# A change to a kernel

A Trainium2 kernel in raw Bass. Each change is traced through the code before it is run; then its result is given, and at the end why.

## The inputs

From the reference program:

~~~python
kernel_name = 'mk_gnn_preln_d4_gnn_r32_5a32ae'
~~~

The reference program's inputs, by name, type and shape:

~~~text
x: float32 [3125, 256]
src: int32 [50000]
dst: int32 [50000]
edge_attr_64: float32 [50000, 64]
edge_weight: float32 [50000]
L0_gnn_W_l1: float32 [256, 256]
L0_gnn_b1: float32 [256]
L0_gnn_W_r1: float32 [256, 256]
L0_gnn_W_l2: float32 [256, 256]
L0_gnn_b2: float32 [256]
L0_gnn_W_r2: float32 [256, 256]
L1_gnn_W: float32 [256, 256]
L1_gnn_b: float32 [256]
L2_gnn_W_message: float32 [320, 256]
L2_gnn_mlp_W0: float32 [256, 256]
L2_gnn_mlp_b0: float32 [256]
L2_gnn_mlp_W1: float32 [256, 256]
L2_gnn_mlp_b1: float32 [256]
L2_gnn_mlp_W2: float32 [256, 256]
L2_gnn_mlp_b2: float32 [256]
L2_gnn_ln_aggr_scale: float32 [256]
L2_gnn_ln_aggr_bias: float32 [256]
L2_gnn_ln_out_scale: float32 [256]
L2_gnn_ln_out_bias: float32 [256]
L3_gnn_W_self: float32 [256, 256]
L3_gnn_W_neigh: float32 [256, 256]
~~~

## The kernel

This version passes the check below. Parts that the changes do not touch are left out, as marked.

~~~python
from contextlib import ExitStack
import numpy as np
import concourse.bass as bass
from concourse import mybir
from concourse.alu_op_type import AluOpType as ALU
F32, F16, BF16, I32 = mybir.dt.float32, mybir.dt.float16, mybir.dt.bfloat16, mybir.dt.int32
ACT = mybir.ActivationFunctionType
AX = mybir.AxisListType
P = 128
N, D, E, DE = 3125, 256, 50000, 64
NT = -(-N // P)
NR = N - (NT - 1) * P
# ... lines 13 to 15 left out
G = 16
PER = P // G
NG = NT * PER
GW = NT * G
# ... lines 20 to 30 left out
NPAIR = NT // 2
# ... lines 32 to 34 left out
CR = 2
# ... lines 36 to 47 left out
def build(nc, x, src, dst, edge_attr, edge_weight, w, out):
    ctx = ExitStack()
    with ctx:
        def sb(name, shape, dt):
            return ctx.enter_context(nc.sbuf_tensor(name, shape, dt))
        def sem(name):
            return ctx.enter_context(nc.semaphore(name))
# ... lines 55 to 76 left out
        stage_w = [region(o_z1 + b * BLKF, BLKF).rearrange("p (t s) -> p t s", s=GW) for b in range(2)]
# ... lines 78 to 83 left out
        front = sb("front", [P, max(6 * NCOL, NCOL + 18 * D)], F32)
        col = front[:, 0:6 * NCOL].rearrange("p (a t) -> p a t", a=6)
        C_T, C_S, C_Q, C_W0, C_W1, C_W2 = range(6)
        e_partw, e_hotw = EC * 3 * DE // 2, EC * P // 2
        e_buf = sb("e_buf", [P, e_partw + e_hotw], F32)
        e_part = e_buf[:, 0:e_partw].bitcast(BF16).rearrange("p (t a f) -> p t a f", a=3, f=DE)
# ... lines 90 to 92 left out
        late = {}
        at = NCOL
        for name, width in (("W_gcn", 2 * D), ("W_msg", 2 * D), ("W_maxk", 4 * D), ("mlp0", 2 * D), ("mlp1", 2 * D),
                            ("mlp2", 2 * D), ("W_edge", D), ("b_gcn", D), ("s_out", D), ("b_out", D)):
            late[name] = front[:, at:at + width]
            at += width
        def wk(ap, n):
            return ap.rearrange("p (k n) -> p k n", n=n)
        W_early = sb("W_early", [P, 2, 2, 2 * D], F32)
        b_early = sb("b_early", [P, 2, D], F32)
        mlp_col = sb("mlp_col", [P, 5, 2], F32)
        ident = sb("ident", [P, P], F32)
        iota1 = sb("iota1", [P, GW], F16)
        off_g = sb("off_g", [P, NG], F32)
        off_n = sb("off_n", [P, NT], F32)
        w_col = sb("w_col", [P, 2, 3], F32)
        e_raw = sb("e_raw", [P, EC, DE], F32)
        e_key = sb("e_key", [P, EC], F32)
        e_sum = sb("e_sum", [P, DE], F32)
        nidx = sb("nidx", [P, 4], F32)
        zeros = sb("zeros", [P, P], BF16)
        ones_row = sb("ones_row", [1, P], F32)
        work = sb("work", [P, 13, D], F32)
        stage_c = [work[:, :, :].rearrange("p a d -> p (a d)")[
            :, b * BLKF // 2:(b + 1) * BLKF // 2].bitcast(F16).rearrange("p (t s) -> p t s", s=GW) for b in range(2)]
        hrow = [work[:, b, :] for b in range(2)]
        hT = [work[:, 2 + b, :] for b in range(2)]
        urow = work[:, 9, :]
        YT, keep1, orow = (work[:, k, :] for k in (1, 3, 4))
        GT = [work[:, 5 + k, :] for k in range(4)]
# ... lines 123 to 129 stand in the diff
        bn_o, mv_o, sd_o, rs_o = small[:, 24:30], small[:, 30:32], small[:, 13:14], small[:, 14:15]
        scale_f = sb("scale", [P, 3, 14], F32)
        scale_i = scale_f[:, :, :].bitcast(I32)
        (conv_scale, conv_back), (top_scale, top_back), (msg_scale, msg_back) = (
            (scale_f[:, k, 8:9], scale_f[:, k, 9:10]) for k in range(3))
        rdeg_conv = sb("rdeg_conv", [P, NT], F32)
        rdeg = sb("rdeg", [P, NT], F32)
        stat = sb("stat", [P, 2, EB], F32)
        scan = work[0:1, 4:8, :].rearrange("o (a b) d -> o a (b d)", a=2)
        tab_f = sb("tab_f", [P, 20, 2], F32)
        tab = sb("tab", [1, 6 * P], I32)
        ea_now = sb("ea_now", [P, P], F32)
        eaT = sb("eaT", [DE, P], F32)
        ps = ctx.enter_context(nc.psum_tensor("ps", [P, 8, 512], F32))
        agg = [ps[:, b, :] for b in range(2)]
        tp = [ps[:, 2 + b, 0:D] for b in range(2)]
        mmo = [ps[:, 4 + b, :] for b in range(2)]
        back_ps, tv, mlp_ps, edge_t = ps[:, 3, 0:D], ps[:, 5, 0:D], ps[:, 6, 0:D], ps[:, 7, 0:P]
        conv_t, conv_ps = ps[:, 6, 0:D], ps[:, 7, 0:D]
        own_t, own_ps = ps[:, 4, 0:D], ps[:, 5, 0:D]
        e_ps = ps[:, 6, 0:3 * DE]
# ... lines 151 to 159 left out
        s_hotQ = sem("q_ready")
        s_hotP = sem("weighted_s_of_pool_ready")
        s_restS = sem("rest_s_ready")
        s_restQ = sem("rest_q_ready")
# ... lines 164 to 174 left out
        s_used = sem("onehots_used")
        s_taken = sem("built_blocks_taken")
        s_store_c = [sem(f"count_block_stored{b}") for b in range(2)]
# ... lines 178 to 181 left out
        s_wlate = sem("late_weights_loaded")
# ... lines 183 to 196 left out
        s_z0 = sem("first_part_ready")
        s_zD = sem("rows_of_dve_ready")
# ... lines 199 to 216 left out
        s_tbfree = sem("mlp_rows_read")
        s_varI = sem("inner_variance_ready")
        s_stdI = sem("inner_deviation_ready")
        s_varO = sem("outer_variance_ready")
        s_stdO = sem("outer_deviation_ready")
        s_ean = sem("edge_sums_at_hand")
        s_eat = sem("edge_sums_transposed")
        s_eac = sem("edge_transpose_copied")
        s_done = sem("rows_final")
        s_out = sem("output_stored")
        block = ctx.enter_context(nc.Block())
        def wait(e, s, v):
            if not isinstance(v, int):
                e.wait_ge(s, e.snap(v))
            elif v > 0:
                e.wait_ge(s, v)
        def long_loop(e, count):
            return nc.Fori(0, count, engines=[e.engine], hint_back_edge=True)
        def staggered(e, phase, body):
            g0 = NT * phase
            for n in range(2):
                body(n, g0 + n, (g0 + n) % 2, n // 2, True, n > 0, False)
            with e.Fori(0, (NT - 3) // 2) as j:
# ... lines 240 to 243 left out
        def pipelined(e, depth, body):
            q0 = NT * (PH_INTER - 1)
            for n in range(depth):
                body(n, (q0 + n) // 2, (q0 + n) % 2)
            with e.Fori(0, (NT - depth) // 2) as j:
                for c in range(2):
                    k = q0 + depth + c
                    body(j * 2 + (depth + c), j + k // 2, k % 2)
            for n in range(depth + (NT - depth) // 2 * 2, NT + depth):
                body(n, (q0 + n) // 2, (q0 + n) % 2)
        def within(n, back):
            return not isinstance(n, int) or 0 <= n - back < NT
# ... lines 256 to 266 left out
        def tiles(e, phase, body, first=0, peel=0):
            k0 = NT * phase + first
            pairs = (NT - first) // 2 - peel
            with e.Fori(0, pairs) as j:
                for c in range(2):
                    body(j * 2 + (first + c), j * 2 + (k0 + c), j + (k0 + c) // 2, (k0 + c) % 2)
            for n in range(first + 2 * pairs, NT):
                g = NT * phase + n
                body(n, g, g // 2, g % 2)
# ... lines 276 to 285 left out
        def edge_chunks(e, kind, c, chunk):
            first, final = (nc.values_load_multi_w_load_instructions(
# ... lines 288 to 297 left out
        def next_set(par, part):
            at = par * SETS + part * P
            return ring[:, at:at + P]
# ... lines 301 to 305 left out
        def q_next(par):
            at = Q_AT + 2 * HW + par * GW
            return ring[:, at:at + GW]
# ... lines 309 to 331 left out
        def _(sp):
# ... lines 333 to 349 left out
            for i, (l, r, b) in enumerate((("W_l1", "W_r1", "b1"), ("W_l2", "W_r2", "b2"))):
                for h, name in enumerate((l, r)):
                    sp.dma_start(W_early[:, i, :, h * D:(h + 1) * D],
                                 w["L0_gnn_" + name].rearrange("(k p) n -> p k n", p=P)).then_inc(s_w, 16)
                sp.dma_start(b_early[:, i, :], w["L0_gnn_" + b].rearrange("(o n) -> o n", o=1).broadcast_to([P, D])
                             ).then_inc(s_w, 16)
            for i, name in enumerate(("mlp_b0", "mlp_b1", "mlp_b2", "ln_aggr_scale", "ln_aggr_bias")):
# ... lines 357 to 360 left out
            def pad_edges(c):
                if not isinstance(c, int):
# ... lines 363 to 373 left out
            def store(c, par):
                pad_edges(c)
                wait(sp, s_taken, c * PER + (PER + CR))
                sp.dma_start(cnt_dram[bass.ds(c * P, P), :].rearrange("(t d) (g s) -> (d g) t s", d=H, g=SG),
                             stage_c[par].rearrange("p t (h s) -> p (t h) s", s=HW)).then_inc(s_store_c[par], 16)
                sp.dma_start(wgt_dram[bass.ds(c * P, P), :].rearrange("(t d) (g s) -> (d g) t s", d=H, g=SG),
                             stage_w[par].rearrange("p t (h s) -> p (t h) s", s=HW)).then_inc(s_store_w[par], 16)
            with sp.Fori(0, NPAIR) as j:
# ... lines 382 to 386 left out
            def keep(n, h, par):
                wait(sp, s_blk[par], h * 16 + 16)
                sp.sem_inc(s_made, 1)
                dst = turned_dram[n] if isinstance(n, int) else \
# ... lines 391 to 393 left out
            for b in range(2):
                sp.wait_ge(s_store_c[b], 16 * NPAIR)
                load_turned(b, b)
# ... lines 397 to 418 stand in the diff
                sp.dma_start(ea_dram[bass.ds(n * P, P), :], e_sum[:, :]).then_inc(s_store_e, 16)
            for i in range(5):
                def load(n, q, h, par, i=i):
                    wait(sp, s_agg, q + 1)
                    if i == 2:
# ... lines 424 to 430 left out
                        if not (isinstance(n, int) and n == 0):
                            store_edges(n - 1)
                    elif i > 0:
                        f = turned_dram[n] if isinstance(n, int) else \
# ... lines 435 to 441 left out
                    if i == 3:
                        wait(sp, s_eat, n)
                        sp.dma_start(ea_now[:, 0:DE], ea_dram[bass.ds(n * P, P), :]).then_inc(s_ean, 16)
# ... lines 445 to 457 stand in the diff
                    for b in range(2):
# ... lines 459 to 461 left out
                elif i == 2:
                    load(0, NT * i, None, 0)
                    tiles(sp, i, load, first=1)
                else:
                    tiles(sp, i, load)
# ... lines 467 to 469 left out
            def store_out(n, g, h, par):
                wait(sp, s_done, n + 1)
                sp.dma_start(out[bass.ds(n * P, P), :], node(X, n)).then_inc(s_out, 16)
            with sp.Fori(0, NT - 1) as n:
                store_out(n, 0, 0, 0)
            sp.wait_ge(s_done, NT)
            sp.dma_start(out[(NT - 1) * P:N, :], X[0:NR, NT - 1, :]).then_inc(s_out, 16)
            sp.wait_ge(s_out, 16 * NT)
        @block.gpsimd
        def _(pool):
# ... lines 480 to 488 left out
            pool.iota(iota1[:, :], pattern=[[1, GW]], base=1, channel_multiplier=0,
                      allow_small_or_imprecise_dtypes=True).then_inc(s_const, 1)
            pool.iota(off_g[:, :], pattern=[[GW, NG]], base=0, channel_multiplier=0,
# ... lines 492 to 500 left out
            pool.memset(eps_inner, LN_EPS_INTER).then_inc(s_const, 1)
            pool.memset(ones_row[:, :], 1.0).then_inc(s_const, 1)
            pool.memset(ring[:, REST_AT + (SLOTS - 1) * SETS:REST_AT + SLOTS * SETS], 0.0)
            pool.memset(col[:, :, 0:1], 0.0).then_inc(s_const, 1)
            pool.memset(ZH[0].rearrange("p (n k) -> p n k", k=ZW)[:, :, 2 * D:2 * D + 2], 1.0).then_inc(s_ones, 1)
            pool.wait_ge(s_rs, 1)
            chain(pool.tensor_scalar(h_all, rs_all, H_SCALE, None, ALU.mult))
            pool.tensor_tensor(shift_all, nmean_all, h_all, ALU.mult).then_inc(s_rs, 1)
            pool.wait_ge(s_prep, PREP_STEPS)
            pool.wait_ge(s_prep_pe, PE_TABLES + 2)
            def second(n):
                wait(pool, s_z0, n + 1 + CR)
# ... lines 513 to 515 left out
            def weigh_pair(c, i, v):
# ... lines 517 to 522 left out
                for k in range(3):
                    m = pool.tensor_scalar(next_set(par, k + 1), next_set(par, 0), w[:, k:k + 1], 1.0,
                                           ALU.mult, ALU.mult)
                m.then_inc(s_hotP, 1)
# ... lines 527 to 536 left out
            with pool.Fori(0, NT) as n:
                mlp_sums(n)
        @block.scalar
        def _(act):
            act.sem_inc(s_hT, CR + NT)
            act.sem_inc(s_z0, CR)
            act.sem_inc(s_zD, CR)
            act.sem_inc(s_taken, CR)
            def take(c, par, t):
                wait(act, s_used, (c * PER + t) * 2 + 6)
                act.activation(stage_c[par][:, t, :], cnt_ps[t % 2][:, 0:GW], ACT.Copy)
                act.activation(stage_w[par][:, t, :], wgt_ps[t % 2][:, 0:GW], ACT.Copy).then_inc(s_taken, 1)
            def weigh_pair(c, i, v):
                n, par = c * PER + i, i % 2
                k_reg = step_of[mybir.EngineType.Activation]
                with act.Fori(high_of(act, v), end_of(act, v)) as t:
                    k = act.snap(k_reg, min_val=0, max_val=1 << 20)
                    wait(act, s_restS, k + 1)
                    act.activation(rest_set(i, 2), rest_set(i, 0), ACT.Copy, scale=one(col[:, C_W1, :], t))
                    act.activation(rest_set(i, 3), rest_set(i, 0), ACT.Copy,
                                   scale=one(col[:, C_W2, :], t)).then_inc(s_restA, 1)
                    act.reg_add(k_reg, k_reg, 1)
            def first_rows(n):
# ... lines 560 to 564 left out
                act.activation(own_row, node(X, n), ACT.Relu, bias=one(shift_all, n),
                               scale=one(h_all, n)).then_inc(s_zD, 1)
            def first_part(n):
                wait(act, s_zD, n + 1 + CR)
                act.activation(span(ZH[0], n * ZW, D), own_row, ACT.Copy).then_inc(s_z0, 1)
            def own_copy(n):
                wait(act, s_ownT, n + 1)
                act.activation(ownT, own_t, ACT.Copy, scale=1.0 / H_SCALE).then_inc(s_ownC, 1)
            def own_take(n):
                wait(act, s_ownM, n + 1)
                act.activation(node(R_, n), own_ps, ACT.Copy).then_inc(s_own, 1)
            def chunk(c, half, par):
                packed = pairs_of(act, mybir.EngineType.Activation, c, "rest")
                for i in range(PER):
                    weigh_pair(c, i, packed[i])
                    if i == 1:
                        wait(act, s_store_c[par], half * 16)
# ... lines 582 to 601 left out
            act.activation(nmean_all, row_sum, ACT.Copy, scale=-1.0 / D).then_inc(s_mean, 1)
# ... lines 603 to 608 left out
            act.activation(sd_all, sq_all, ACT.Sqrt, bias=eps_outer, scale=1.0 / D).then_inc(s_std, 1)
# ... lines 610 to 620 left out
            def copy_transpose(g, par):
                wait(act, s_tp, g + 1 + CR)
                wait(act, s_mm, g - 1 + CR)
                act.activation(hT[par], tp[par], ACT.Relu).then_inc(s_hT, 1)
            def first_z(n, g, par, z, scale=1.0):
                wait(act, s_mm, g + 1 + CR)
                act.activation(span(z, n * ZW, D), mmo[par][:, 0:D], ACT.Copy, scale=scale).then_inc(s_z0, 1)
            def row_phase(phase, z, ln, ahead=None):
                g0 = NT * phase
                if ahead:
                    ahead(0)
                    ahead(1)
                deviation(ln)
                copy_transpose(g0, g0 % 2)
                def body(n, g, h, par):
                    if ahead and not (isinstance(n, int) and n == NT - 1):
                        ahead(n + 1)
# ... lines 638 to 640 left out
                tiles(act, phase, body, first=1, peel=1 if ahead else 0)
                z(NT - 1, g0 + NT - 1, (g0 + NT - 1) % 2)
            def copy_conv(n):
                wait(act, s_moT, n + 1)
                wait(act, s_conv, n)
                act.activation(mean_T, conv_t, ACT.Copy, scale=1.0 / H_SCALE).then_inc(s_moC, 1)
            def sage1(n, g, par, half, at0, at1, at2):
# ... lines 648 to 652 left out
                if isinstance(n, int) and n == 1:
# ... lines 654 to 657 left out
            def whole_z(n, g, par):
                wait(act, s_mm, g + 1 + CR)
                act.activation(span(ZFULL[0], n * D, D), mmo[par][:, 0:D], ACT.Copy).then_inc(s_z0, 1)
# ... lines 661 to 663 left out
            def cast_edges(k, t):
                wait(act, s_eraw, k * 16 + 16)
                wait(act, s_eused, k)
                act.activation(e_part[:, :, 0, :], e_raw[:, :, :], ACT.Copy).then_inc(s_epart, 1)
                wait(act, s_erest, k + 1)
                act.activation(e_part[:, :, 1, :], e_raw[:, :, :], ACT.Copy).then_inc(s_epart, 1)
            row_phase(PH_GCN, lambda n, g, par: first_z(n, g, par, ZH[1], msg_scale), NT + 1,
                      ahead=lambda n: edge_chunks(act, mybir.EngineType.Activation, n, cast_edges))
            g0 = NT * PH_INTER
            def message_rows(n, par):
                wait(act, s_agg, n + (NT * 3 + 1 + CR))
                wait(act, s_inner, n)
                act.activation(irow, agg[par][:, 0:D], ACT.Relu, scale=msg_back).then_inc(s_aggfree, 1)
            def edge_copy(n):
                wait(act, s_eat, n + 1)
                act.activation(eaT[:, :], edge_t[0:DE, :], ACT.Copy, scale=msg_scale[0:DE, :]).then_inc(s_eac, 1)
            def inner_deviation(n):
                wait(act, s_varI, n + 1)
                act.activation(sd, mv[:, 1:2], ACT.Sqrt, bias=eps_inner).then_inc(s_stdI, 1)
            def outer_deviation(n, k):
                wait(act, s_varO, n * 2 + (k + 1))
                act.activation(sd_o, mv_o[:, 1:2], ACT.Sqrt, bias=(eps_inner, eps_outer)[k]).then_inc(s_stdO, 1)
            def inner_rows(n):
                wait(act, s_tv, n + 1)
                for k in range(2):
                    a = act.activation(GT[0][:, k * P:(k + 1) * P], tv[:, k * P:(k + 1) * P], ACT.Identity,
                                       bias=mlp_col[:, 4, k:k + 1], scale=mlp_col[:, 3, k:k + 1])
# ... lines 691 to 697 left out
            def transpose_out(n):
                wait(act, s_tp, n + (g0 + 1 + CR))
                wait(act, s_mm, n + (g0 + CR))
                act.activation(hT[0], tp[0], ACT.Relu).then_inc(s_hT, 1)
            def take_top(n, par):
                wait(act, s_mm, n + (g0 + 1 + CR))
                if not (isinstance(n, int) and n < 2):
                    wait(act, s_zD, n + (g0 - 1 + CR))
                act.activation(keep[par], mmo[0][:, 0:D], ACT.Copy, scale=top_scale)
                act.activation(node(R_, n), mmo[0][:, D:2 * D], ACT.Copy).then_inc(s_z0, 1)
            def inter(n, h, par):
                if within(n, 1):
                    message_rows(n - 1, 1 - par)
                if within(n, 0):
                    edge_copy(n)
                if within(n, 2):
                    mlp(n - 2, 0)
                if within(n, 1):
                    inner_deviation(n - 1)
                if within(n, 3):
                    outer_deviation(n - 3, 0)
                if within(n, 4):
                    transpose_out(n - 4)
                if within(n, 2):
                    mlp(n - 2, 1)
                if within(n, 3):
                    outer_deviation(n - 3, 1)
                if within(n, 4):
                    take_top(n - 4, par)
                if within(n, 2):
                    mlp(n - 2, 2)
                if within(n, 1):
# ... lines 730 to 732 left out
        def _(dve):
# ... lines 734 to 788 left out
            for nb in range(2):
                o = slice(nb, nb + 1)
                tiles_under(first[:, o], 0, 2 * nb, ALU.is_lt)
# ... lines 792 to 794 left out
            chain(dve.scalar_tensor_tensor(out=f, in0=first, scalar=1.0, in1=last, op0=ALU.add, op1=ALU.min))
# ... lines 796 to 809 left out
            chain(dve.tensor_scalar(e_first, first, float(ET - 1), None, ALU.min))
# ... lines 811 to 827 left out
            def edge_cols(n, into, wide, t, s_Q):
                dve.tensor_scalar(into, iota1[:, 0:wide], one(off_g, n), one(col[:, C_Q, :], t),
                                  ALU.add, ALU.is_equal).then_inc(s_Q, 1)
            def hot_pair(c, i, v, fixed_):
                n, par = c * PER + i, i % 2
                k_reg = step_of[mybir.EngineType.DVE]
                wait(dve, s_used, n * 2 + 1)
                edge_cols(n, q_first(par), HW, high_of(dve, fixed_), s_hotQ)
# ... lines 836 to 841 stand in the diff
                    edge_rows(rest_set(i, 0), t, s_restS)
                    dve.tensor_scalar(rest_set(i, 1), iota1[:, 0:P], one(col[:, C_S, :], t), one(col[:, C_W0, :], t),
                                      ALU.is_equal, ALU.mult)
# ... lines 845 to 851 stand in the diff
                    hot_pair(c, i, packed[i], packed[PER + i])
            chain = drained(dve)
            dve.sem_inc(s_aggfree, CR)
# ... lines 855 to 865 left out
            def hrow_free(g):
                wait(dve, s_tp, g - 1 + CR)
            def second_part(n, g, par, scale):
                wait(dve, s_z0, g + 1 + CR)
                return dve.scalar_tensor_tensor(out=span(ZH[1], n * ZW + D, D), in0=mmo[par][:, 0:D], scalar=scale,
                                                in1=span(ZH[1], n * ZW, D), op0=ALU.mult, op1=ALU.subtract)
            def agg_read(q):
                wait(dve, s_agg, q + 1 + CR)
            def agg_done():
                dve.sem_inc(s_aggfree, 1)
            def sage_post(n, g, par):
                second_part(n, g, par, conv_scale)
                dve.tensor_tensor(node(R_, n), mmo[par][:, D:2 * D], b_early[:, 1, :], ALU.add).then_inc(s_zD, 1)
            def row_phase(phase, pre, post, beside=None, early=None, late_step=None):
                g0 = NT * phase
# ... lines 881 to 886 left out
                def body(n, g, h, par):
                    if late_step and isinstance(n, int) and n == NT - 1:
# ... lines 889 to 893 left out
                tiles(dve, phase, body, first=1, peel=1 if beside or late_step else 0)
# ... lines 895 to 923 left out
            def conv_scales():
# ... lines 925 to 927 left out
                                              in1=bias_c[:, 0:1], op0=ALU.mult, op1=ALU.add))
                step(dve.tensor_tensor(bias_c[:, 0:1], ps[:, 7, 2 * P + 1:2 * P + 2], bias_c[:, 0:1], ALU.mult))
# ... lines 930 to 937 stand in the diff
                a = agg[1 - par]
                chain(dve.tensor_scalar(one(rdeg, n), a[:, D:D + 1], 1.0, None, ALU.max))
                chain(dve.reciprocal(one(rdeg, n), one(rdeg, n)))
                wait(dve, s_moT, n)
# ... lines 942 to 947 stand in the diff
            def sage1(n, g, par, half, at0, at1, at2):
                if isinstance(n, int) and n == 1:
# ... lines 950 to 958 left out
            def pre_sage2(n, g, par):
                agg_read(g - NT)
                hrow_free(g)
                chain(dve.scalar_tensor_tensor(out=urow, in0=agg[1 - par][:, 0:D], scalar=one(rdeg_conv, n),
# ... lines 963 to 966 left out
            def post_sage2(n, g, par):
                wait(dve, s_z0, g + 1 + CR)
                dve.sem_inc(s_zD, 1)
            dve.wait_ge(s_wlate, 16 * 11)
            largest(1, 4, wk(late["W_maxk"], 2 * D)[:, :, 0:D])
            largest(2, 4, wk(late["W_msg"], D))
# ... lines 973 to 981 left out
            def pre_gcn(n, g, par):
                agg_read(g - NT)
                hrow_free(g)
                chain(dve.tensor_tensor(urow, agg[1 - par][:, 0:D], late["b_gcn"], ALU.add))
# ... lines 986 to 988 left out
                dve.tensor_tensor(node(X, n), node(X, n), late["b_out"], ALU.add)
                dve.tensor_scalar(node(R_, n), urow, 0.0, None, ALU.max)
                dve.tensor_copy(hrow[par], urow).then_inc(s_row, 1)
            def post_gcn(n, g, par):
                second_part(n, g, par, msg_scale).then_inc(s_zD, 1)
# ... lines 994 to 1023 left out
            def inter(n, h, par):
# ... lines 1025 to 1033 left out
                if t:
                    wait(dve, s_z0, top + (g0 + 1 + CR))
                    dve.sem_inc(s_made, 1)
                pick(kept)
                if i:
                    wait(dve, s_aggfree, mine + (NT * 3 + 1 + CR))
# ... lines 1040 to 1072 left out
                    dve.scalar_tensor_tensor(out=orow, in0=orow, scalar=mv_o[:, 0:1], in1=late["s_out"],
                                             op0=ALU.subtract, op1=ALU.mult)
# ... lines 1075 to 1091 left out
                if t:
                    dve.tensor_tensor(span(ZH[0], top * ZW + D, D), cand, span(ZH[0], top * ZW, D),
                                      ALU.subtract).then_inc(s_zD, 1)
                if o:
# ... lines 1096 to 1098 left out
                    wait(dve, s_tp, out_ + (g0 + CR))
# ... lines 1100 to 1103 left out
            def last(n, g, h, par):
                agg_read(g - NT)
                chain(dve.scalar_tensor_tensor(out=urow, in0=agg[1 - par][:, 0:D], scalar=one(rdeg, n),
# ... lines 1107 to 1109 left out
            tiles(dve, PH_MAXK, last)
        @block.tensor
        def _(pe):
            pe.sem_inc(s_used, 4)
            pe.sem_inc(s_restused, 2)
            pe.sem_inc(s_tp, CR + NT)
            pe.sem_inc(s_mm, CR + NT)
            pe.sem_inc(s_agg, CR)
# ... lines 1118 to 1122 left out
            for a, from_ in enumerate((part_f[:, 1], part_f[:, 8], part_f[:, 7], rows[:, 2])):
# ... lines 1124 to 1134 left out
            for k, (t, nb) in enumerate(((14, 0), (14, 1), (15, 0), (15, 1), (18, 0), (18, 1))):
# ... lines 1136 to 1140 left out
            def product(bank, wide, rows_, cols, start=False):
                return pe.matmul(bank[:, 0:wide], rows_, cols, start=start, stop=True, skip_group_check=True)
            def build_pair(c, i, v):
                n, par = c * PER + i, i % 2
                counts, weights = cnt_ps[par], wgt_ps[par]
                k_reg = step_of[mybir.EngineType.PE]
                wait(pe, s_taken, n + 1)
                wait(pe, s_hotQ, n * 2 + 1)
                product(counts, HW, rest_set(i - 1, 0), q_first(par), start=True)
# ... lines 1150 to 1155 stand in the diff
                    product(counts, GW, rest_set(i, 0), q_rest(par))
                    product(weights, GW, rest_set(i, 1), q_rest(par))
                    wait(pe, s_restA, k + 1)
# ... lines 1159 to 1170 stand in the diff
                    m = pe.transpose(own_t[:, k * P:(k + 1) * P], own_row[:, k * P:(k + 1) * P], ident[:, :])
                m.then_inc(s_ownT, 1)
# ... lines 1173 to 1181 left out
            with long_loop(pe, NT) as c:
                packed = pairs_of(pe, mybir.EngineType.PE, c, "rest")
                for i in range(PER):
# ... lines 1185 to 1187 left out
                    elif i == 7:
                        own_multiply(c)
            pe.wait_ge(s_taken, NG + CR)
            pe.wait_ge(s_own, NT)
            def transpose_rows(g, par):
                wait(pe, s_row, g + 1)
                wait(pe, s_hT, g - 1 + CR)
# ... lines 1195 to 1197 left out
            def multiply(g, par, W):
                wait(pe, s_hT, g + 1 + CR)
                wait(pe, s_z0, g - 1 + CR)
                wait(pe, s_zD, g - 1 + CR)
# ... lines 1202 to 1206 left out
            def aggregate(i, n, q, h, par, b0, b1):
                if b0 == 0:
                    wait(pe, s_blk[par], h * 16 + 16)
                    wait(pe, s_aggfree, q - 1 + CR)
                for b in range(b0, b1):
                    if i == 2:
                        m = pe.matmul(agg[par][:, 0:D], BLK32[par][:, b * P:(b + 1) * P],
                                      ZFULL[0][:, b * D:(b + 1) * D], start=(b == 0), stop=(b == NT - 1),
                                      skip_group_check=True)
                        continue
                    for part, wide in ((1, D + (i == 0)), (0, D)):
                        m = pe.matmul(agg[par][:, 0:wide], BLK16[par][:, b * P:(b + 1) * P],
                                      ZH[zin(i)][:, b * ZW + part * D:b * ZW + part * D + wide],
                                      start=(b == 0 and part == 1), stop=(b == NT - 1 and part == 0),
                                      skip_group_check=True)
                if b1 == NT:
                    m.then_inc(s_agg, 1)
# ... lines 1224 to 1229 stand in the diff
                def chunk(k, t):
                    wait(pe, s_ehot, k + 1)
# ... lines 1232 to 1236 left out
                edge_chunks(pe, mybir.EngineType.PE, n, chunk)
                pe.matmul(ps[:, 6, 500:501], zeros[:, :], zeros[:, 0:1], start=False, stop=True,
# ... lines 1239 to 1250 stand in the diff
                    if late_step and isinstance(n, int) and n == NT - 1:
                        late_step()
                    aggregate(i, n, q, h, par, 0, c0)
# ... lines 1254 to 1256 left out
                    aggregate(i, n, q, h, par, c0, c1)
                    multiply(q + (NT - 1), par, W)
# ... lines 1259 to 1266 stand in the diff
                for k in range(2):
                    m = pe.transpose(conv_t[:, k * P:(k + 1) * P], mean_row[:, k * P:(k + 1) * P], ident[:, :])
                m.then_inc(s_moT, 1)
            def conv_multiply(n):
                wait(pe, s_moC, n + 1)
                wait(pe, s_row, n + NT)
                for k in range(2):
                    m = pe.matmul(conv_ps, mean_T[:, k * P:(k + 1) * P], W_early[:, 0, k, 0:D], start=(k == 0),
                                  stop=(k == 1))
                m.then_inc(s_conv, 1)
            def sage1(n, g, par, half, at0, at1, at2):
                cuts = [0, 9, 14, 17, 21, NT]
                first = isinstance(n, int)
                steps = [lambda: (spread_row(12, 0) if first and n == 1 else None,
                                  conv_transpose(n - 1) if at1 else None),
                         lambda: (pe.wait_ge(s_scale, 14) if first and n == 1 else None,
                                  conv_multiply(n - 1) if at1 else None),
# ... lines 1284 to 1292 stand in the diff
            def turn_largest(steps, cols):
                pe.wait_ge(s_scale, steps)
                for j, (k, c) in enumerate(cols):
# ... lines 1296 to 1302 left out
            z_ready(0)
# ... lines 1304 to 1306 left out
            pe.wait_ge(s_wlate, 16 * 11)
            def late_largest():
                turn_largest(SCALE_CONV + 8, ((1, 4), (2, 4)))
            def late_spread():
                spread_row(SCALE_CONV + 9, 1)
            row_layer(1, wk(late["W_gcn"], D), 19, 23, early=late_largest, late_step=late_spread)
# ... lines 1313 to 1319 stand in the diff
                wait(pe, s_ean, n * 16 + 16)
                wait(pe, s_eac, n)
                pe.transpose(edge_t, ea_now[:, :], ident[:, :]).then_inc(s_eat, 1)
            def edges_add(n, par):
                wait(pe, s_eac, n + 1)
                pe.matmul(agg[par][:, 0:D], eaT[:, :], late["W_edge"][0:DE, :], start=False, stop=False,
                          skip_group_check=True)
            def inner_transpose(n):
                wait(pe, s_inner, n + 1)
                wait(pe, s_g0, n)
                for k in range(2):
                    m = pe.transpose(tv[:, k * P:(k + 1) * P], inner_row[:, k * P:(k + 1) * P], ident[:, :])
                m.then_inc(s_tv, 1)
            def mlp_layer(n, l):
# ... lines 1334 to 1338 left out
                W = wk(late[f"mlp{l}"], D)
# ... lines 1340 to 1350 left out
            def top_transpose(n):
                wait(pe, s_row, n + (g0 + 1))
                wait(pe, s_hT, n + (g0 + CR))
# ... lines 1354 to 1356 left out
            def top_multiply(n):
                wait(pe, s_hT, n + (g0 + 1 + CR))
                wait(pe, s_z0, n + (g0 + CR))
                for k in range(2):
# ... lines 1361 to 1369 stand in the diff
                if within(n, 3):
                    back(n - 3)
                blocks(2, 5)
                if within(n, 2):
                    mlp_layer(n - 2, 0)
                blocks(5, 8)
                if within(n, 0):
                    edges_add(n, par)
                if within(n, 4):
                    top_transpose(n - 4)
                blocks(8, 11)
                if within(n, 2):
                    mlp_layer(n - 2, 1)
                blocks(11, 14)
                if within(n, 4):
                    top_multiply(n - 4)
                blocks(14, 16)
                if within(n, 2):
                    mlp_layer(n - 2, 2)
                blocks(16, 22)
                if within(n, 1):
                    inner_transpose(n - 1)
# ... lines 1392 to 1398 stand in the diff
            "L2_gnn_ln_out_bias", "L3_gnn_W_self", "L3_gnn_W_neigh"]
_INPUTS = ["x", "src", "dst", "edge_attr_64", "edge_weight"] + _WEIGHTS
# ... lines 1401 to 1413 left out
~~~

## The check

Each version is built for the chip and then run in the instruction-level simulator with its race detector on. The run must end, and the outputs must be finite and agree with the reference within bounds. A version can fail by a data race, a semaphore race, a deadlock, NaN or inf, wrong values, a read of memory that it has not written, or a refusal by the build. The simulator fills memory that was never written with NaN and refuses most reads of bytes that still belong to an earlier tile.

## Change 1, to the kernel above

~~~diff
--- before.py
+++ after.py
@@ -123,7 +123,7 @@
         irow, inner_row, keep0, cand = (work[:, k, :] for k in (9, 10, 11, 12))
         keep = [keep0, keep1]
         count_scratch = work[:, 8:10, :].rearrange("p a d -> p (a d)")[:, 0:ET]
-        mean_row, mean_T = work[:, 6, :], work[:, 10, :]
+        mean_row, mean_T = work[:, 7, :], work[:, 10, :]
         small = sb("small", [P, 32], F32)
         bn, mv, sd, rs, eps_outer, eps_inner, mx8 = (small[:, 0:6], small[:, 6:8], small[:, 9:10], small[:, 10:11],
                                                      small[:, 11:12], small[:, 12:13], small[:, 16:24])
@@ -397,22 +397,24 @@
             for b in range(2):
                 keep(b, 0, b)
             store(NT - 1, 0)
-            for par in range(2):
-                sp.wait_ge(s_store_c[par], 16 * ((NT + 1 - par) // 2))
-            def load_late_weights():
+            def load_late_weights(turn):
                 sp.wait_ge(s_used, 2 * NG + 4)
+                if turn == 1:
+                    for h, of in enumerate(("L3_gnn_W_neigh", "L3_gnn_W_self")):
+                        sp.dma_start(wk(late["W_maxk"], 2 * D)[:, :, h * D:(h + 1) * D],
+                                     w[of].rearrange("(k p) n -> p k n", p=P)).then_inc(s_wlate, 16)
+                    sp.dma_start(wk(late["W_msg"], D), w["L2_gnn_W_message"][0:D, :].rearrange("(k p) n -> p k n", p=P)
+                                 ).then_inc(s_wlate, 16)
+                    sp.dma_start(late["W_edge"][0:DE, :], w["L2_gnn_W_message"][D:D + DE, :]).then_inc(s_wlate, 16)
+                    return
+                if turn == 2:
+                    for name, of in (("b_gcn", "L1_gnn_b"), ("s_out", "L2_gnn_ln_out_scale"), ("b_out", "L2_gnn_ln_out_bias")):
+                        sp.dma_start(late[name], w[of].rearrange("(o n) -> o n", o=1).broadcast_to([P, D])
+                                     ).then_inc(s_wlate, 16)
+                    return
                 for name, of in (("W_gcn", "L1_gnn_W"), ("mlp0", "L2_gnn_mlp_W0"), ("mlp1", "L2_gnn_mlp_W1"),
                                  ("mlp2", "L2_gnn_mlp_W2")):
                     sp.dma_start(wk(late[name], D), w[of].rearrange("(k p) n -> p k n", p=P)).then_inc(s_wlate, 16)
-                sp.dma_start(wk(late["W_msg"], D), w["L2_gnn_W_message"][0:D, :].rearrange("(k p) n -> p k n", p=P)
-                             ).then_inc(s_wlate, 16)
-                sp.dma_start(late["W_edge"][0:DE, :], w["L2_gnn_W_message"][D:D + DE, :]).then_inc(s_wlate, 16)
-                for h, of in enumerate(("L3_gnn_W_neigh", "L3_gnn_W_self")):
-                    sp.dma_start(wk(late["W_maxk"], 2 * D)[:, :, h * D:(h + 1) * D],
-                                 w[of].rearrange("(k p) n -> p k n", p=P)).then_inc(s_wlate, 16)
-                for name, of in (("b_gcn", "L1_gnn_b"), ("s_out", "L2_gnn_ln_out_scale"), ("b_out", "L2_gnn_ln_out_bias")):
-                    sp.dma_start(late[name], w[of].rearrange("(o n) -> o n", o=1).broadcast_to([P, D])
-                                 ).then_inc(s_wlate, 16)
             start_walk(sp, mybir.EngineType.SP)
             def store_edges(n):
                 wait(sp, s_etaken, n + 1)
@@ -445,13 +447,19 @@
                 if i == 0:
                     load(2, 2, 1, 0)
                     load(3, 3, 1, 1)
-                    load_late_weights()
-                    with sp.Fori(2, NT // 2) as j:
+                    def keep_and_load(j, turn=None):
                         keep(j * 2 - 2, j - 1, 0)
                         load(j * 2, j * 2, j, 0)
                         keep(j * 2 - 1, j - 1, 1)
                         load(j * 2 + 1, j * 2 + 1, j, 1)
+                        if turn is not None:
+                            load_late_weights(turn)
+                    for turn in range(3):
+                        keep_and_load(2 + turn, turn)
+                    with sp.Fori(5, NT // 2) as j:
+                        keep_and_load(j)
                     keep(NT - 3, NT // 2 - 1, 0)
+                    sp.wait_ge(s_store_c[0], 16 * (NPAIR + 1))
                     load(NT - 1, NT - 1, NT // 2, 0)
                     keep(NT - 2, NT // 2 - 1, 1)
                     keep(NT - 1, NT // 2, 0)
@@ -836,6 +844,7 @@
                 u = low_of(dve, fixed_)
                 wait(dve, s_used, n * 2 + 2)
                 edge_rows(next_set(par, 0), u, s_hotS)
+                edge_cols(n, q_next(par), GW, u, s_hotQ)
                 dve.reg_add(room, k_reg, 1)
                 with dve.Fori(high_of(dve, v), end_of(dve, v)) as t:
                     wait(dve, s_restused, dve.snap(room, min_val=1, max_val=1 << 20))
@@ -845,7 +854,6 @@
                     edge_cols(n, q_rest(par), GW, t, s_restQ)
                     dve.reg_add(k_reg, k_reg, 1)
                     dve.reg_add(room, k_reg, 2)
-                edge_cols(n, q_next(par), GW, u, s_hotQ)
             with long_loop(dve, NT) as c:
                 packed = pairs_of(dve, mybir.EngineType.DVE, c, "both")
                 for i in range(PER):
@@ -930,8 +938,7 @@
                 powers(0, bias_c[:, 0:1])
                 assert step.v == SCALE_CONV
             dve.wait_ge(s_own, NT)
-            for par in range(2):
-                dve.wait_ge(s_store_c[par], 16 * ((NT + 1 - par) // 2))
+            dve.wait_ge(s_store_c[1], 16 * NPAIR)
             dve.sem_inc(s_row, NT)
             def mean(n, g, par):
                 agg_read(g - NT)
@@ -942,6 +949,8 @@
                 dve.tensor_scalar(mean_row, a[:, 0:D], one(rdeg, n), None, ALU.mult).then_inc(s_mo, 1)
                 agg_done()
             def convolved(n, g, par):
+                if isinstance(n, int) and n == 0:
+                    dve.wait_ge(s_store_c[0], 16 * (NPAIR + 1))
                 wait(dve, s_conv, n + 1)
                 hrow_free(g)
                 dve.tensor_tensor(hrow[par], conv_ps, node(R_, n), ALU.add).then_inc(s_row, 1)
@@ -1150,6 +1159,12 @@
                 product(weights, HW, rest_set(i - 1, 1), q_first(par), start=True)
                 product(weights, HW, rest_set(i - 1, 2), q_first(par))
                 product(weights, HW, rest_set(i - 1, 3), q_first(par)).then_inc(s_used, 1)
+                wait(pe, s_hotQ, n * 2 + 2)
+                product(counts, GW, next_set(par, 0), q_next(par))
+                wait(pe, s_hotP, n + 1)
+                product(weights, GW, next_set(par, 1), q_next(par))
+                product(weights, GW, next_set(par, 2), q_next(par))
+                product(weights, GW, next_set(par, 3), q_next(par)).then_inc(s_used, 1)
                 with pe.Fori(high_of(pe, v), end_of(pe, v)):
                     k = pe.snap(k_reg, min_val=0, max_val=1 << 20)
                     wait(pe, s_restQ, k + 1)
@@ -1159,12 +1174,6 @@
                     product(weights, GW, rest_set(i, 2), q_rest(par))
                     product(weights, GW, rest_set(i, 3), q_rest(par)).then_inc(s_restused, 1)
                     pe.reg_add(k_reg, k_reg, 1)
-                wait(pe, s_hotQ, n * 2 + 2)
-                product(counts, GW, next_set(par, 0), q_next(par))
-                wait(pe, s_hotP, n + 1)
-                product(weights, GW, next_set(par, 1), q_next(par))
-                product(weights, GW, next_set(par, 2), q_next(par))
-                product(weights, GW, next_set(par, 3), q_next(par)).then_inc(s_used, 1)
             def own_transpose(n):
                 wait(pe, s_zD, n + 1 + CR)
                 for k in range(2):
@@ -1224,6 +1233,11 @@
             def z_ready(phase):
                 for s in (s_z0, s_zD):
                     pe.wait_ge(s, NT * (phase + 1) + CR)
+            def begun_early(i, b0, b1, n=0):
+                q = NT * i + n
+                for s in (s_z0, s_zD):
+                    pe.wait_ge(s, NT * i + b1 + CR)
+                aggregate(i, n, q, q // 2, q % 2, b0, b1)
             def edge_walk(n):
                 wait(pe, s_etaken, n)
                 pe.matmul(ps[:, 6, 0:1], zeros[:, :], zeros[:, 0:1], start=True, stop=True, skip_group_check=True)
@@ -1239,12 +1253,11 @@
                           skip_group_check=True).then_inc(s_ebuilt, 1)
             def row_layer(i, W, c0, c1, beside=None, early=None, late_step=None):
                 phase = i + 1
-                z_ready(i)
                 q0, g0 = NT * i, NT * phase
-                aggregate(i, 0, q0, q0 // 2, q0 % 2, 0, c0)
                 if beside:
                     beside(0)
-                aggregate(i, 0, q0, q0 // 2, q0 % 2, c0, NT)
+                z_ready(i)
+                aggregate(i, 0, q0, q0 // 2, q0 % 2, NT - 1, NT)
                 if early:
                     early()
                 def body(n, q, h, par):
@@ -1259,8 +1272,11 @@
                     aggregate(i, n, q, h, par, c1, NT)
                 tiles(pe, i, body, first=1, peel=1 if late_step else 0)
                 g = g0 + NT - 1
+                begun_early(phase, 0, 12)
                 transpose_rows(g, g % 2)
+                begun_early(phase, 12, 18)
                 multiply(g, g % 2, W)
+                begun_early(phase, 18, NT - 1)
             def conv_transpose(n):
                 wait(pe, s_mo, n + 1)
                 wait(pe, s_moC, n)
@@ -1284,9 +1300,12 @@
                          lambda: transpose_rows(g - 2, par) if at2 else None,
                          lambda: multiply(g - 2, par, W_early[:, 1]) if at2 else None,
                          lambda: None]
+                ahead = [0, 6, 12, 14, 16, 16] if first and n == NT else [16, 18, 20, 21, 22, NT - 1]
                 for k, step in enumerate(steps):
                     if at0:
                         aggregate(0, n, n, half, 1 - par, cuts[k], cuts[k + 1])
+                    elif ahead[k] < ahead[k + 1]:
+                        begun_early(1, ahead[k], ahead[k + 1])
                     step()
                 if first and n == 0:
                     turn_largest(8, ((0, 4), (0, 5)))
@@ -1313,7 +1332,6 @@
             start_walk(pe, mybir.EngineType.PE)
             row_layer(2, wk(late["W_msg"], D), 12, 18, beside=edge_walk)
             i = 3
-            z_ready(i)
             q0, g0 = NT * i, NT * PH_INTER
             maxk_w = wk(late["W_maxk"], 2 * D)
             def edges_in(n):
@@ -1361,9 +1379,20 @@
                     m = pe.matmul(mmo[0], hT[0][:, k * P:(k + 1) * P], maxk_w[:, k, :], start=(k == 0), stop=(k == 1))
                 m.then_inc(s_mm, 1)
             def inter(n, h, par):
+                final = 18
+                if isinstance(n, int) and n > NT + 1:
+                    upto = [final, 20, 22, 23]
+                    for ahead in range(2):
+                        begun_early(4, upto[n - NT - 2], upto[n - NT - 1], ahead)
                 def blocks(b0, b1):
-                    if within(n, 0):
+                    if isinstance(n, int) and n == 0:
+                        if b1 == NT:
+                            z_ready(i)
+                            aggregate(i, 0, q0, h, par, NT - 1, NT)
+                    elif within(n, 0):
                         aggregate(i, n, n + q0, h, par, b0, b1)
+                    elif n < NT + 2 and b0 < final:
+                        begun_early(4, b0, min(b1, final), n - NT)
                 blocks(0, 2)
                 if within(n, 0):
                     edges_in(n)
@@ -1392,7 +1421,10 @@
                 blocks(22, NT)
             pipelined(pe, 5, inter)
             z_ready(4)
-            tiles(pe, 4, lambda n, q, h, par: aggregate(4, n, q, h, par, 0, NT))
+            for n in range(2):
+                q = NT * 4 + n
+                aggregate(4, n, q, q // 2, q % 2, NT - 2, NT)
+            tiles(pe, 4, lambda n, q, h, par: aggregate(4, n, q, h, par, 0, NT), first=2)
 _WEIGHTS = ["L0_gnn_W_l1", "L0_gnn_b1", "L0_gnn_W_r1", "L0_gnn_W_l2", "L0_gnn_b2", "L0_gnn_W_r2", "L1_gnn_W",
             "L1_gnn_b", "L2_gnn_W_message", "L2_gnn_mlp_W0", "L2_gnn_mlp_b0", "L2_gnn_mlp_W1", "L2_gnn_mlp_b1",
             "L2_gnn_mlp_W2", "L2_gnn_mlp_b2", "L2_gnn_ln_aggr_scale", "L2_gnn_ln_aggr_bias", "L2_gnn_ln_out_scale",
~~~

### Trace

1. Hunks in diff order.
 - `mean_row` moves from `work` row 6 to row 7.
 - SP drops its two `s_store_c` waits; `load_late_weights` is split into three turns.
 - SP phase 0: Fori trips 2 to 4 are peeled, each followed by a weights turn. A wait `s_store_c[0]` >= 16*13 now stands before `load(NT - 1)`.
 - DVE `hot_pair`: the `q_next` one-hot (`s_hotQ`) moves ahead of the rest loop.
 - DVE waits only for `s_store_c[1]` before phase 0; `convolved` waits for `s_store_c[0]` at n = 0.
 - PE `build_pair`: the "next" products, with the second `s_used` increment, move ahead of the rest loop (banks of `cnt_ps`, `wgt_ps`).
 - PE adds `begun_early` and uses it in `row_layer`, `sage1`, `inter` and the final phase (agg banks 0 and 1; `s_z0`, `s_zD`, `s_blk`, `s_aggfree`).

2. Sizes: N = 3125 gives NT = 25, so NPAIR = 12, NG = 200, GW = 400. A stage block is 8 × 400 fp16 = 1600 fp32 columns. `stage_c[0]` therefore covers `work` columns 0 to 1599 and `stage_c[1]` covers 1600 to 3199. Row 6 (1536 to 1791) straddles both; row 7 (1792 to 2047) lies in `stage_c[1]` only. Does `mean` write over a block still being stored? `dve.wait_ge(s_store_c[1], 16 * NPAIR)` awaits all 12 odd stores, which closes row 7. `hrow` is rows 0 and 1 in `stage_c[0]`, first written in `convolved(0)` behind the new wait for 13 stores. `mean_T`, row 10, is in `stage_c[1]` and is written after `s_moT`, which follows `mean`. This move is sound.

3. SP waits. Could `s_store_c[0]` >= 192 be met by mixed DMAs? Store 24 is issued only after `sp.wait_ge(s_store_c[b], 16 * NPAIR)`, so just 12 transfers are in flight or done by then. Block 24 is loaded only behind 16*13 = 208. Both waits are met by full counts only.

4. Late weights overwrite `front`, which also holds `col`. `s_used >= 2 * NG + 4` no longer proves that the last rest loop has ended. Turn 0, however, follows `load(4)` and `load(5)`, and `load(4)` waits for `s_agg` >= 5, which with the initial 2 is three aggregates. Those sit on the PE after the whole build, and the last rest products needed `s_restQ` and `s_restA` from DVE and ACT. The `col` reads in those loops are ordered before the overwrite.

5. DVE `hot_pair`. `s_hotQ` counts first then next for each pair in both versions, and PE waits 2n+1 then 2n+2 in the same order. `q_next(par)` is written after `s_used` >= 2n+2. With the initial 4 that is 2n-2 increments, the second increment of pair n-2, which follows the last read of that buffer. The new position suits the new product order.

6. PSUM bits in the new order: `product(counts, HW, ..., start=True)` clears the bank's bits and sets HW columns; next, GW wide, accumulates there and overwrites the others; rest then accumulates. The sum does not depend on the order, and no column starts from stale data.

7. Who else uses the moved second `s_used` increment? ACT's `take` is printed whole: `wait(act, s_used, (c * PER + t) * 2 + 6)`, then Copy from `cnt_ps[t % 2]` and `wgt_ps[t % 2]`. For pair n it needs 2n+6, and with `pe.sem_inc(s_used, 4)` that is 2n+2 increments: exactly the second one of pair n. Before, that increment stood after the rest loop and so marked finished banks. Now it is attached to the last "next" product, ahead of `with pe.Fori(high_of(pe, v), end_of(pe, v))`. Pair 0: the value reaches 6 after next, while its rest products into the same banks are still to come. `take` on pair 0 needs 6.

8. Does another chain hold ACT back? The caller lies partly in omitted lines, so possible positions are bounded from printed ones. PE opens pair n with `wait(pe, s_taken, n + 1)`, which with CR = 2 initial needs takes 0 to n-2. Suppose take n-2 came after `weigh_pair` of pair n. With two rest steps in pair n, DVE's second step needs `room = k + 2`, thus PE's first rest step of pair n. That needs take n-2, which is behind ACT's own loop: a deadlock. So the design puts take n-2 before `weigh_pair` n, that is, at most one pair late. The `s_store_c[par]` wait at `i == 1` fits a first take of t = 0 there.

9. Take n-1 after `weigh_pair` n, one rest step per pair (250 edges per group on average and 128 per tile make this typical). Let k be pair n's step, so k-1 is pair n-1's. ACT waits for `s_restS` >= k+1. DVE's step k waited for `s_restused` >= k+1, which with the initial 2 means k-1 increments: steps 0 to k-2 done. Step k-1 is not covered. DVE's `s_used` wait at 2n+2 covers pair n-2's next only. `s_restA` runs from ACT to PE, the wrong direction. Take directly after its own `weigh_pair` has still less order. Hence ACT reads `cnt_ps[(n-1) % 2]` while PE may still be writing step k-1 into that bank.

10. Could in-order PE completion help? Matmuls complete in program order by the Trainium skill's TensorE page, but that makes the next increment precede the rest products; it gives ACT nothing about later ones. The skill's PSUM page says that TensorE writing and ScalarE reading one bank × quadrant at once is a collision, not arbitrated. The store of a partial sum would also give wrong counts.

11. A possible second consequence: `q_rest(par)`. If pair n-1 has an empty rest loop, step k-1 belongs to pair n-2 with the same `par`. Formerly `s_used` >= 2n+2 covered its rest loop; now it does not. Whether such a pair occurs depends on omitted lines.

12. `begun_early`. At the end of `row_layer(1)`, phase 2 blocks 0 to 11 need `s_z0` >= 50+12+2, rows already multiplied. Blocks up to 24 exclude row 24, which `z_ready` awaits later. `s_aggfree` at q-1+CR is q-1 frees, aggregates 0 to q-2. `start` stays on b = 0 and `stop` on b = 24 by the resumed ranges, with no gap in 0-12-18-24-25. In `inter`, ranges 0-18, then 18-20-22-23, then NT-2 to NT join up for both n = 0 and 1. No cycle or gap shows on the printed lines.

13. Weighing: steps 7 to 9 give an unordered ScalarE read against TensorE writes of the same PSUM banks, met in the first build chunk at the first pair with a rest step. Wrong values would only follow from it. The remaining doubt is an extra wait in omitted lines of `chunk`. The forecast is a data race.

Verdict before the run: it fails with a data race (chance of passing: 14 in 100).

### Result

The version failed with a data race.

~~~text
PsumBankConflict: PSUM bank conflict (core 0): Activation READ(ps) and the earlier PE WRITE(ps) both use PSUM bank 0, partitions 0-31, and nothing orders them: the earlier instruction is PE instruction #41 and engine Activation is only synchronized with PE instructions through #40.
Prior Instruction I-4995 :  PE Matmult wait:S[rest_q_ready]>=R[PE_tmp_4992] out=[dt.float32@ps_set:[[4096, 128], [1, 400]]] in=[dt.bfloat16@e_buf_set+4272:[[5760, 128], [1, 400]], dt.bfloat16@e_buf_set+1024:[[5760, 128], [1, 128]]] start_tensor_calc=False stop_tensor_calc=True tile_size=(128, 128) tile_position=(0, 0) 
Current Instruction I-1009 : ACT Activation wait:S[onehots_used]>=6 out=[dt.float16@work_set:[[6656, 128], [1, 400]]] in=[dt.float32@ps_set:[[4096, 128], [1, 400]], 0, 1, 0] func=ActivationFunctionType.Copy 
~~~

## Trying a fix

Step 7: Activation I-1009, waiting `onehots_used` >= 6, is `take` on pair 0; PE #41, I-4995, waiting `rest_q_ready`, is its rest counts product into bank 0. Only the last `next_set` product must follow the loop: its completing increment then covers both banks and step 11's `q_rest`.

~~~diff
--- before.py
+++ after.py
@@ -1165,5 +1165,4 @@
                 product(weights, GW, next_set(par, 1), q_next(par))
                 product(weights, GW, next_set(par, 2), q_next(par))
-                product(weights, GW, next_set(par, 3), q_next(par)).then_inc(s_used, 1)
                 with pe.Fori(high_of(pe, v), end_of(pe, v)):
                     k = pe.snap(k_reg, min_val=0, max_val=1 << 20)
@@ -1175,4 +1174,5 @@
                     product(weights, GW, rest_set(i, 3), q_rest(par)).then_inc(s_restused, 1)
                     pe.reg_add(k_reg, k_reg, 1)
+                product(weights, GW, next_set(par, 3), q_next(par)).then_inc(s_used, 1)
             def own_transpose(n):
                 wait(pe, s_zD, n + 1 + CR)
~~~

Matmuls complete in order, so the second increment again marks finished rest products. Still two increments per pair; three next products stay early and the sums keep the same terms. The new risk is the early wait for `s_hotP`: Pool's partly omitted chunk could wait for ACT while ACT needs PE's rest steps. The `begun_early` ranges and narrowed store waits were also never reached. Both risks look moderate. Chance of passing: 73 in 100.

The patched version passed the check.

The pass shows that putting the pair's second increment after the rest loop is enough to order the read, and that the early `s_hotP` wait causes no deadlock on these inputs; the patched version was not run on a chip. It cures the fault. It gives up the early place of one product of four; DVE's early `q_next` and `begun_early` stay. No run tested DVE's early `q_next` alone, so it is not proven separately. The forecast's worry about Pool guessed at left-out lines.

## Why change 1 failed

The deciding rule comes from the code's wait arithmetic: where a compute instruction carries the increment that reaches the count, a wait for that count covers its engine's compute work ahead of the increment, and nothing that the same engine issues later. Before the change, the second `s_used` increment stood after the rest loop, so `take` read finished banks.

By the Trainium skill's PSUM page, TensorE writing and ScalarE reading one bank × quadrant at once is a collision that hardware does not arbitrate. An early read would also take a partial sum. A run on a chip could return wrong data (not tried).

The trace in hindsight. The forecast was right, and step 7 decided it. One detail of step 1 is false: the final phase calls `aggregate` directly and not `begun_early`, which `inter` calls for it. Steps 8 and 9 bounded ACT's place through the left-out caller and guessed at one rest step per pair; the message settles that no other chain orders the read. Step 11's second fault, reuse of `q_rest(par)` after a pair with an empty rest loop, cannot occur: left-out lines set `end` to `last` + 1 and `rest` to at most `last`, so every pair has at least one rest step. Step 5 holds with the patch, which keeps DVE's early `q_next`. The patched version also keeps every `begun_early` range of step 12 and passed with them.

To carry over. When an instruction that carries a semaphore increment is moved ahead of other work of its engine, list every wait that counts on that increment. Check that each waiter needs only the work now before the increment, or is ordered after the remaining work by another wait.
